# A change to a kernel

A Trainium2 kernel in Tile for eight cores. Each change is traced through the code before it is run; then its result is given, and at the end why.

## The inputs

From the reference program:

~~~python
kernel_name = 'mk_flamingo_gated_d1_seqx_r4_8085e8'
~~~

The reference program's inputs, by name, type and shape, before any split over the cores:

~~~text
x: bfloat16 [32, 100, 512]
ctx_1024: bfloat16 [32, 361, 256]
g_xattn: bfloat16 [1]
g_ffn: bfloat16 [1]
L0_xattn_Wq: bfloat16 [512, 2048]
L0_xattn_Wk: bfloat16 [256, 2048]
L0_xattn_Wv: bfloat16 [256, 2048]
L0_xattn_Wo: bfloat16 [2048, 512]
L0_xattn_gq: bfloat16 [128]
L0_xattn_gk: bfloat16 [128]
L0_ffn_w_gate: bfloat16 [2048, 512]
L0_ffn_w_up: bfloat16 [2048, 512]
L0_ffn_w_down: bfloat16 [512, 2048]
~~~

## The kernel

This version passes the check below.

~~~python
import math
import concourse.bass as bass
import concourse.tile as tile
from concourse import mybir
from concourse.masks import make_identity
F32 = mybir.dt.float32
BF16 = mybir.dt.bfloat16
ACT = mybir.ActivationFunctionType
ALU = mybir.AluOpType
AX = mybir.AxisListType
ALL = ("core_a", "core_b", "hbm")
GROUPS = [list(range(8))]
MAGIC = 12582912.0
SHIFT, BOUND = 50.0, 120.0
NB, S, SKV, DIM, CD, H, D, FF = 4, 100, 361, 512, 256, 16, 128, 2048
CH = [(0, 128), (128, 128), (256, 105)]
NBUF = {"k": 2, "s": 2, "a": 2, "m": 1, "w": 1}
ORDER = """
l0 l0 fw l0 c0 c0:v k0.3 k0.3:a k0.3:g k0.2 k0.2:a l0 l0 gn l0:v k0.1 k0.1:v k0.1:g k0.0 gn gn gn k0.0:a q0 q0:a
k0.2:a k1.2 k1.2:v th k1.1 k1.1:v q0:a th k1.0 j0 j0 k1.0:a j0 k1.3 q1 n0.1 th k1.1:v gn gn k1.3:v j0 j0 th q1:a q1:a
k2.0 th k2.0:v n0.2 k0.0:g n0.0 n0.3 k1.3:v i0 i0 k1.0:g k2.0:g k2.2 k2.2:v s0.2 j1 j1 q2 n1.1 n1.0 s0.0 q2:v k1.2:v
k2.1 j1 s0.2 j1 s0.0 k2.3 n1.3 n1.2 k2.1:a l1 l2 k2.1:v k2.2:g s0.1 k3.0 k2.3:a l1 i1 l1 k3.0:a k2.3:g s0.1 n2.2 s0.3
s0.3 d0:g k3.1 k3.1:a k3.1:g d0:g k3.2 n2.1 n2.3 n2.0 q3 j1 l1 q2:v l1 j2 c1 k3.3 l3 q3:a j2 i2 j2 k3.2:a i1 l1:v c1:v
s1.0 j2 k3.3:v s1.0 k4.1 k4.1:a s1.2 q4 s1.2 j2 b0 k3.0:g k4.3 s1.1 n3.1 s1.3 l2 q4:a wa q3:v wa j3 s1.1 k4.3:a k3.3:g
n3.3 k4.2 p0 k3.2:g n3.2 c2 k4.0 n3.0 s1.3 i2 p0:a j3 q4:g i3 k4.3:g k4.1:g wa k4.2:a b0 c2:v wa wa r0 wa r0:v s2.2 j4
p1 k5.3 s2.1 n4.3 o0 n4.1 wa k4.2:g k4.0:a s2.2 j3 p1:v k5.3:v o0 r1 r1:v wb d1:v k4.0:g d1:g s2.0 k5.1 l2 s2.1 k5.0
j3 l2 j3 wb wb q5 s2.3 k5.1:a s2.0 k5.0:a j4 q5:a k6.0 q6 b1 n4.0 i3 s2.3 k6.0:a l3 j4 q6:a s3.0 n4.2 i4 k5.2 wo0.0
k5.1:g n5.1 s3.2 k5.2:a s3.0 k5.0:g k5.3:g j4 n5.3 k6.1 s3.1 k6.3 n5.0 b1 j4 i4 s3.2 k6.1:a s3.1 d2:g k5.2:g d2:g q5:a
o1 l2 p2 p2:a o1 k6.3:a l2:a q6:g s3.3 q7 k6.2 q7:a s3.3 r2 s4.1 wc0 wc1 wc0 wc2 wc1 wc2 k7.0 r2:a k6.2:a k7.0:a s4.1
n5.2 k6.1:g k6.2:g d3:v b2 s4.0 j5 wo0.1 d3:g i5 s4.0 k7.1 q7:g k6.0:g k7.0:g k6.3:g j5 k7.1:a k7.1:g b2 wc3 r3 wc0
s4.3 k7.2 wc0:a j5 r3:a i5 s4.3 k8.0 j6 s4.2 o2 s4.2 k7.2:v p3 o2 k7.3 j5 wc1 j6 p3:a wc2 wc1:a wc2:a k7.3:a k8.0:v j5
q8 b3 wc4 wc3 q8:a b3 c3 n6.2 c3:a n6.1 n6.3 s5.2 s5.2 wo0.2 s5.0 k8.1 n6.0 wc3 s5.0 l3 o3 s5.1 j6 i6 k8.0:a s5.1 r4
k7.3:a r4:a wc3:v q8:g k8.2 s5.3 o3 wc5 wc4 k8.1:v wc5 k7.2:g d4:g d4:g p4 wc4 n7.0 j7 j6 k8.3 n7.1 n7.2 i6 s5.3 p4:a
k8.3:a k8.2:a wc4:v j6 n7.3 wc5 wc5:v wd fp r5 r5:a s6.0 b4 s6.2 wo0.3 k9.1 s6.0 j7 j7 i7 k9.1:a wt0:a i7 s6.2 d5:g q9
j8 k9.0 k9.0:a k9.3 s6.1 n8.0 s6.1 k9.3:a b4 k8.2:g k8.3:g k9.0:g k8.1:g q9:v l3 j7 j7 o4 s6.3 k9.2 s6.3 o4 n8.2 p5
d5:v n8.3 s7.2 b5 k9.2:v s7.0 k10.0 j8 s7.2 p5:v b5 wo1.0 n8.1 s7.3 q9:g d6:g k9.1:g s7.0 k10.0:a k9.3:a k10.1 k10.1:a
i8 d6:g q10 s7.3 wt0 j9 n9.1 p6 k9.2:v q10:a n9.2 ln0 ln0 s7.1 i8 j8 j8 p6:a s7.1 k10.3 k10.3:a d7:g q11 j8 r6 l3 s8.1
q10:g ln0 ln0 ln0 ln0 ln0 ln0 ln0 ln0 j9 q11:a r6:a l3:a o5 o5 b6 s8.1 n9.0 k10.2 s8.3 k11.2 k10.2:a ln0 k11.2:a s8.3
s8.0 n9.3 i9 k10.1:g r7 k11.0 wo1.1 k12.0 s8.2 k11.0:a r7:a k12.0:a i9 j9 s8.0 b6 ln0 k10.0:v k10.3:g k10.2:g q11:g
d7:g n10.1 o6 o6 k11.1 j9 j10 k11.3 j9 xq0 s8.2 k11.3:v k11.1:v p7 xq0:a j10 p7:a b7 s9.3 s9.3 n10.0 s9.1 k12.2 n10.3
s9.1 k12.2:a g0.0 s9.0 wo1.2 o7 g0.0 j10 g0.0 g0.0 s9.0 s9.2 n10.2 g0.6 i10 s9.2 k11.2:g d8:v b7 o7 wo1.3 j11 r8
k11.1:v j11 g0.6 j11 g0.6 g0.0 k11.0:v k12.0:a wt1:v g0.0 r8:a g0.6 j10 wt1 ln1 j10 ln1 g0.6 ln1 i10 g0.1 n11.0 g0.1
g0.1 g0.1 g0.1 g0.4 g0.4 g0.6 p8 ln1 g0.4 p8:a ln1 g0.4 q12 q12:a g0.1 g0.1 g0.4 ln1 g0.4 k12.3 d8:g k12.3:a p9 p9:a
b8 s10.3 s10.3 g0.3 g0.3 b8 g0.2 g0.3 g0.2 k13.0 q13 s10.0 n11.1 o8 s10.1 n11.2 k13.0:v g0.3 g0.2 g0.2 q13:a g0.2
s10.0 o8 g0.2 r9 s10.1 q12:g d9:g k11.3:g n11.3 i11 j11 s10.2 r9:a s10.2 k13.2 n12.0 k12.1 k12.1:a ln1 g0.3 d9:g j11
ln1 q13:g k12.3:g ln1 g0.3 g0.3 q14 s11.3 p10 i11 q14:a k13.2:a s11.3 p10:a b9 s11.2 j12 j12 j12 k13.1 k13.1:a g0.5
g0.5 s11.2 d10:g k12.1:g k12.2:g k13.2:g d10:g k13.0:g n12.2 n12.3 o9 k14.0 k13.3 k14.0:a s11.1 s11.0 b9 ln1 o9 j12
k14.1 r10 k13.3:a s11.1 s11.0 k13.1:g d11:g q14:g d11:g j12 g0.6 g0.3 b10 g0.7 s12.2 s12.0 n12.1 r10:a k14.1:a g0.5
b10 i12 g0.7 k13.3:a g0.5 i12 g0.7 g0.5 g0.5 g0.7 g0.7 ln1 k15.1 r11 n13.2 j13 n13.0 n13.1 p11 n13.3 r11:v g0.7 ln1
wo2.0 b11 k14.3 k15.1:a p11:a i13 j13 s12.2 k14.3:a s12.0 wo2.1 k14.2 xq1 k14.2:a xq1:a k15.3 s12.1 o10 s12.1 j13
k15.3:a b11 g1.6 g1.6 g1.6 o11 o10 g0.5 g0.7 o11 g0.7 g0.5 s12.3 wo2.2 j13 wo2.3 k14.2:g k14.1:g k14.3:g k14.0:a g1.6
i13 s12.3 wt2:a j14 g1.6 g0.7 h0 j13 g1.6 h0 g1.6 h0 k15.0 wt2 k15.2 ln2 hb0 x0.0 ln2 hb0 ln2 x0.0 x0.2 k15.0:a j14
k15.2:a g1.1 g1.1 g1.1 g1.1 g1.1 ln2 g1.0 g1.0 j14 g1.2 g1.2 q15 r12 g1.0 g1.2 g1.0 q15:a g1.2 ln2 r12:a x0.1 g1.1 ln2
x0.2 g1.0 x0.3 g1.2 g1.0 ln2 g1.2 ln2 g1.3 g1.3 g1.3 g1.3 g1.3 n14.2 n14.1 n14.3 s13.3 j14 n14.0 s13.3 i14 s13.0 ln2
g1.3 j14 g1.3 x0.3 p12 g1.1 x0.1 ln2 p12:v d12:g q15:g g1.7 s13.0 s13.1 g1.7 s13.1 i14 y0.0 s13.2 g1.4 s13.2 j15
k15.0:g d12:g s14.2 b12 n15.0 y0.1 k15.3:g n15.3 s14.0 y0.2 g1.7 ln2 g1.4 g1.7 s14.2 j15 s14.0 g1.4 j15 b12 ln2 y0.3
yt0:a s14.1 o12 o12 s14.3 j15 s14.1 g1.4 s14.3 g1.5 g1.5 g1.3 g1.7 p13 yt0 g1.4 j15 g1.7 g1.4 ob0 p13:a g1.5 g1.5 g1.5
g1.7 g1.5 k15.2:g d13:g d13:g k15.1:g xq2 r13 r13:a xq2:a n15.1 n15.2 p14 p14:a b13 s15.1 d14:g se0 d14:g g2.7 s15.0
g2.2 r14 i15 g2.7 i15 s15.0 g2.7 r14:a s15.1 b13 g1.5 b14 s15.3 s15.2 s15.3 g2.2 s15.2 g2.2 d15:g d15:g g2.2 g2.7
wo3.0 o13 g1.7 g1.5 b14 o14 g1.7 o13 o14 h1 h1 g2.7 g2.2 g2.7 g2.2 h1 p15 r15 p15:a b15 g2.6 r15:a g2.6 g2.6 o15 hb1
wo3.1 g2.1 b15 wo3.2 g2.6 g2.6 x1.1 o15 wo3.3 x1.2 g2.6 g2.1 g2.1 g2.1 g2.1 x1.1 g2.1 g2.3 g2.3 ln3 ln3 ln3 g2.3 g2.0
g2.0 g2.3 ln3 ln3 ln3 g2.3 ln3 g2.3 ln3 g2.0 g2.0 g2.0 ln3 g2.0 ln3 ln3 ok x1.0 ok x1.0 g2.1 x1.2 ln3 x1.3 x1.3 g2.5
g2.4 g2.4 g2.5 g2.5 g2.5 g2.3 hb1 g2.6 g2.5 g2.5 g2.4 g2.4 g2.4 g2.4 y1.0 y1.1 y1.2 y1.3 yt1:a ok xq3 yt1 ob1 se1
xq3:a g3.0 st g3.0 g2.3 g2.5 g2.7 g2.5 g2.7 g2.7 g3.6 g3.0 g3.6 h2 g3.4 g3.6 h2 h2 hb2 hb2 x2.1 x2.0 x2.1 x2.0 g3.3
g3.2 x2.3 x2.3 x2.2 g3.3 x2.2 g3.4 g3.2 g3.2 g3.4 g3.3 g3.3 g3.6 y2.0 y2.1 y2.2 y2.3 yt2:a g0.1 g3.2 g2.0 g3.4 g3.1
yt2 ob2 se2 g3.1 g3.1 g3.1 g3.3 g3.5 g3.7 g3.5 g3.5 g3.5 g3.5 h3 g3.7 g3.7 g3.7 h3 h3 h3 hb3 x3.0 x3.0 x3.1 x3.1 x3.2
x3.2 x3.3 x3.3 hb3 y3.0256 y3.1256 y3.2256 y3.3256 ob3.256 se3.256 y3.00 g0.4 g3.0 g1.2 g2.1 g0.0 g2.4 g3.1 g0.2 g1.1
ok y3.10 y3.20 g1.0 g2.2 ok g1.4 y3.30 ob3.0 se3.0 ok
"""
def input_shard_spec():
    return {
        "x": (ALL, None, None),
        "ctx_1024": (ALL, None, None),
        "L0_ffn_w_gate": (ALL, None),
        "L0_ffn_w_up": (ALL, None),
        "L0_ffn_w_down": (None, ALL),
    }
def kernel(tc: tile.TileContext, ins: dict, outs: list) -> None:
    nc = tc.nc
    V, A, P, T, SY = nc.vector, nc.scalar, nc.gpsimd, nc.tensor, nc.sync
    x, ctx = ins["x"], ins["ctx_1024"]
    out = outs[0]
    with tc.sbuf_pool(name="pp", bufs=1) as pp, tc.psum_pool(name="psum", bufs=1) as ps:
        wpool = tc.sbuf_pool(name="wp", bufs=1)
        wp = wpool.__enter__()
        def bank(tag, shape, dt=F32):
            return ps.tile(shape, dt, tag=tag, name="ps_" + tag, bufs=NBUF[tag])
        A.preload_act_table_set("natural_log_exp_and_others")
        x_sb = pp.tile([S, NB, DIM], BF16, name="x_sb")
        wo = pp.tile([128, H, DIM], BF16, name="wo")
        gat = pp.tile([128, 8, 3072], BF16, name="gat")
        loc = wp.tile([128, 3072], BF16, name="loc")
        wq = pp.tile([128, 4, H * D], BF16, name="wq")
        wk = pp.tile([128, 2, H * D], BF16, name="wk")
        wv = pp.tile([128, 2, H * D], BF16, name="wv")
        ctxn = pp.tile([128, NB, 3, CD], BF16, name="ctxn")
        ctxTs = {}
        xnT = pp.tile([128, 4, NB, S], BF16, name="xnT")
        g2 = pp.tile([128, 2], BF16, name="g2")
        gs = pp.tile([128, 1], F32, name="gs")
        gg = pp.tile([128, 2], BF16, name="gg")
        tgx = pp.tile([128, 2], F32, name="tgx")
        ws = pp.tile([128, 3], F32, name="ws")
        idq = pp.tile([S, S], F32, name="idq")
        fl = pp.tile([128, 2], F32, name="fl")
        soc = pp.tile([128, 2], F32, name="soc")
        cst = pp.tile([128, 4], F32, name="cst")
        wgn = wp.tile([128, 2, DIM], BF16, name="wgn")
        wun = wp.tile([128, 2, DIM], BF16, name="wun")
        wdn = wp.tile([128, 4, 256], BF16, name="wdn")
        dens = pp.tile([S, NB, 16], BF16, name="dens")
        gsf = pp.tile([128, 1], F32, name="gsf")
        gb = pp.tile([128, 1], F32, name="gb")
        bad = pp.tile([128, 1], F32, name="bad")
        okc = pp.tile([S, 8, 1], F32, name="okc")
        flag = pp.tile([1, 1], mybir.dt.int32, name="flag")
        mcx = pp.tile([S, NB], F32, name="mcx")
        x1 = pp.tile([S, NB, DIM], F32, name="x1")
        identf = pp.tile([128, 128], F32, name="identf")
        identb = pp.tile([128, 128], BF16, name="identb")
        make_identity(nc, identb[:])
        V.tensor_copy(identf[:], identb[:])
        wqv = ins["L0_xattn_Wq"][:, :].rearrange("(c p) n -> p c n", p=128)
        wkv = ins["L0_xattn_Wk"][:, :].rearrange("(c p) n -> p c n", p=128)
        wvv = ins["L0_xattn_Wv"][:, :].rearrange("(c p) n -> p c n", p=128)
        def ld_ctx(b, e):
            e.dma_start(out=ctxn[:, b, 0:2, :], in_=ctx[b, 0:256, :].rearrange("(j p) c -> p j c", p=128))
            e.dma_start(out=ctxn[0:105, b, 2, :], in_=ctx[b, 256:361, :])
        def ld_w(t, v, g):
            SY.dma_start(out=t[:, :, g * 512:(g + 1) * 512], in_=v[:, :, g * 512:(g + 1) * 512])
        ld_ctx(0, SY)
        A.dma_start(out=x_sb[:, 0, :], in_=x[0, :, :])
        ld_w(wk, wkv, 0)
        ld_w(wq, wqv, 0)
        A.dma_start(out=g2[:, 0:1], in_=ins["L0_xattn_gq"][:].rearrange("(p o) -> p o", o=1))
        A.dma_start(out=g2[:, 1:2], in_=ins["L0_xattn_gk"][:].rearrange("(p o) -> p o", o=1))
        ld_w(wk, wkv, 1)
        ld_w(wq, wqv, 1)
        ld_w(wv, wvv, 0)
        ld_w(wk, wkv, 2)
        ld_w(wq, wqv, 2)
        ld_w(wv, wvv, 1)
        SY.dma_start(out=x_sb[:, 1:4, :], in_=x[1:4, :, :].rearrange("b s d -> s b d"))
        ld_w(wk, wkv, 3)
        ld_w(wq, wqv, 3)
        ld_w(wv, wvv, 2)
        ld_ctx(1, SY)
        ld_w(wv, wvv, 3)
        SY.dma_start(out=wgn[:], in_=ins["L0_ffn_w_gate"][:, :].rearrange("(j p) c -> p j c", p=128))
        SY.dma_start(out=wun[:], in_=ins["L0_ffn_w_up"][:, :].rearrange("(j p) c -> p j c", p=128))
        SY.dma_start(out=wdn[:], in_=ins["L0_ffn_w_down"][:, :].rearrange("(j p) c -> p j c", p=128))
        for b in range(2, NB):
            ld_ctx(b, SY)
        A.dma_start(out=gg[:, 0:1], in_=ins["g_xattn"][:].rearrange("(p o) -> p o", p=1).broadcast_to([128, 1]))
        A.dma_start(out=gg[:, 1:2], in_=ins["g_ffn"][:].rearrange("(p o) -> p o", p=1).broadcast_to([128, 1]))
        wov = ins["L0_xattn_Wo"][:, :].rearrange("(h p) n -> p h n", p=128)
        SY.dma_start(out=wo[:, 0:6, :], in_=wov[:, 0:6, :])
        zero = wp.tile([128, 384], BF16, name="zero")
        V.memset(zero[:], 0.0)
        onesb = pp.tile([128, 1], BF16, name="onesb")
        V.memset(onesb[:], 1.0)
        onesf = pp.tile([128, 128], F32, name="onesf")
        V.memset(onesf[:], 1.0 / (FF * DIM))
        V.tensor_scalar(idq[:], identf[:S, :S], 127.0, None, op0=ALU.mult)
        magic = pp.tile([128, 1], F32, name="magic")
        V.memset(magic[:], MAGIC)
        kqs = []
        for i in range(6):
            t = pp.tile([128, 384], BF16, name=f"kq{i}")
            V.memset(t[:, SKV:384], 0.0)
            kqs.append(t)
        def warm(n, cols=384):
            pd = bank("w", [128, 384])
            for _ in range(n):
                T.matmul(pd[:, :cols], zero[:, 0:128], zero[:, :cols], start=True, stop=True)
        pick = [""]
        def cp(dst, src, e, scale=None):
            e = pick[0] or e
            if e == "a":
                A.activation(dst, src, ACT.Copy, scale=1.0 if scale is None else scale)
            elif scale is not None:
                V.tensor_scalar(dst, src, scale, None, op0=ALU.mult)
            else:
                V.tensor_copy(dst, src)
        def sq(dst, src, e):
            e = pick[0] or e
            if e == "a":
                A.activation(dst, src, ACT.Square)
            else:
                (P if e == "g" else V).tensor_tensor(dst, src, src, op=ALU.mult)
        def ln1(b):
            st = pp.tile([S, 6], F32, name="st", bufs=2)
            mv = pp.tile([S, 2], F32, name="mv", bufs=2)
            V.bn_stats(st[:], x_sb[:, b, :])
            V.bn_aggr(mv[:], st[:])
            yield
            rs = pp.tile([S, 1], F32, name="rs", bufs=2)
            A.activation(rs[:], mv[:, 1:2], ACT.Ln, bias=1e-5)
            yield
            A.activation(rs[:], rs[:], ACT.Exp, scale=-0.5)
            yield
            xn = pp.tile([S, DIM], BF16, name="xn", bufs=1)
            V.tensor_scalar(xn[:], x_sb[:, b, :], mv[:, 0:1], rs[:], op0=ALU.subtract, op1=ALU.mult)
            yield
            pt = bank("s", [128, 4, S], BF16)
            for c in range(4):
                T.transpose(pt[:, c, :], xn[:, c * 128:(c + 1) * 128], identb[:S, :S])
            yield
            cp(xnT[:, :, b, :], pt[:], "a")
        def ctx_t(b):
            pt = bank("s", [128, 2, 384], BF16)
            for c in range(2):
                for (o, n) in CH:
                    T.transpose(pt[:, c, o:o + n], ctxn[:n, b, o // 128, c * 128:(c + 1) * 128], identb[:n, :n])
            yield
            ctxTs[b] = pp.tile([128, 2, 384], BF16, name="ctxT", bufs=2)
            cp(ctxTs[b][:, :, 0:SKV], pt[:, :, 0:SKV], "v" if b else "a")
        def bcast(dst, col, n=S):
            T.matmul(dst, col.broadcast_to([n, 128]), identb[:n, :n], start=True, stop=True)
        part = pp.tile([128, 3, 2], F32, name="part")
        parts = pp.tile([128, 8, 6], F32, name="parts")
        thr = pp.tile([128, 6], F32, name="thr")
        def wabs():
            for i, w in enumerate((wgn, wun, wdn)):
                for hf in range(2):
                    jk = wp.tile([128, 512], BF16, name="jk", bufs=1)
                    src = w[:].rearrange("p a b -> p (a b)")[:, hf * 512:(hf + 1) * 512]
                    if hf == 0:
                        A.activation(jk[:], src, ACT.Abs, accum_out=part[:, i, hf:hf + 1])
                    else:
                        V.tensor_reduce(part[:, i, hf:hf + 1], src, axis=AX.X, op=ALU.add, apply_absolute_value=True)
                    yield
            with tc.collective(replica_groups=GROUPS, shared_outs=[parts[:]], sems=1) as cc:
                (recv,) = cc.sems
                inc = cc.remote_dma_broadcast_einops(parts[:], part[:].rearrange("p f h -> p (f h)"), remote_sem=recv, repeat="R p f -> S p R f")
                cc.wait_inc(recv, inc, acquire=[parts[:]])
            P.memset(wo[0:1, 6, 0:1], 0.0)
            SY.dma_start(out=wo[:, 6:16, :], in_=wov[:, 6:16, :])
        def wquant():
            tot = pp.tile([128, 3], F32, name="tot")
            V.tensor_reduce(tot[:], parts[:].rearrange("p r (f h) -> p f r h", h=2), axis=AX.XY, op=ALU.add)
            yield
            pm = bank("w", [128, 3])
            T.matmul(pm[:], onesf[:], tot[:], start=True, stop=True)
            yield
            V.tensor_scalar(ws[:], pm[:], 1e-5, None, op0=ALU.max)
            V.tensor_scalar(thr[:, 0:3], ws[:], 0.5, None, op0=ALU.mult)
            V.tensor_scalar(thr[:, 3:6], ws[:], -0.5, None, op0=ALU.mult)
            V.tensor_scalar(cst[:, 0:1], ws[:, 0:1], 0.15, -1.0, op0=ALU.min, op1=ALU.mult)
            V.scalar_tensor_tensor(bad[:], ws[:, 0:1], 0.15, bad[:], op0=ALU.is_gt, op1=ALU.max)
            V.tensor_tensor(cst[:, 1:2], ws[:, 0:1], ws[:, 1:2], op=ALU.mult)
            V.tensor_scalar(cst[:, 2:3], ws[:, 2:3], 1.0 / 127.0, None, op0=ALU.mult)
            V.tensor_copy(fl[:, 0:1], cst[:, 1:2])
            V.tensor_copy(fl[:, 1:2], ws[:, 1:2])
            V.tensor_scalar(soc[:], fl[:], cst[:, 2:3], tgx[:, 1:2], op0=ALU.mult, op1=ALU.mult)
            V.reciprocal(fl[:], fl[:])
            V.tensor_scalar(fl[:], fl[:], 1e-5, None, op0=ALU.mult)
        def wquant_v(i, half):
            w = (wgn, wun, wdn)[i]
            if i < 2:
                src = w[:, half, :].rearrange("p (d e) -> p d e", d=4)
            else:
                src = w[:, :, half * 128:(half + 1) * 128]
            lo = wp.tile([128, 4, 128], BF16, name="lo", bufs=2)
            V.tensor_scalar(lo[:], src, thr[:, 3 + i:4 + i], None, op0=ALU.is_lt)
            yield
            wt = wp.tile([128, 4, 128], BF16, name="wt", bufs=3)
            V.scalar_tensor_tensor(wt[:], src, thr[:, i:i + 1], lo[:], op0=ALU.is_gt, op1=ALU.subtract)
            yield
            pt = bank("s", [128, 4, 128], BF16)
            for d in range(4):
                T.transpose(pt[:, d, :], wt[:, d, :], identb[:])
            yield
            if i < 2:
                dst = loc[:, i * 1024:(i + 1) * 1024].rearrange("p (d e) -> p d e", d=4)[:, :, half * 128:(half + 1) * 128]
            else:
                dst = loc[:, 2048 + half * 512:2048 + (half + 1) * 512].rearrange("p (d e) -> p d e", d=4)
            cp(dst, pt[:], "av"[half])
        def wgather():
            with tc.collective(replica_groups=GROUPS, shared_outs=[gat[:]], sems=1) as cc:
                (recv,) = cc.sems
                inc = cc.remote_dma_broadcast_einops(gat[:], loc[:], remote_sem=recv, repeat="R p f -> S p R f")
                cc.wait_inc(recv, inc, acquire=[gat[:]])
        U = [{} for _ in range(16)]
        oTs, rbs = {}, {}
        def q_mm(u):
            b, g = u // 4, u % 4
            pq = bank("a", [128, 4, S])
            for hl in range(4):
                h = g * 4 + hl
                for c in range(4):
                    T.matmul(pq[:, hl, :], wq[:, c, h * D:(h + 1) * D], xnT[:, c, b, :], start=c == 0, stop=c == 3)
            yield
            qb = pp.tile([128, 4, S], BF16, name="qb", bufs=3)
            cp(qb[:], pq[:], "a")
            U[u]["qb"] = qb
            yield
            q2 = pp.tile([128, 4, S], BF16, name="q2", bufs=2)
            sq(q2[:], qb[:], "g")
            U[u]["q2"] = q2
        def mbank(u):
            if "m" not in U[u]:
                U[u]["m"] = bank("m", [128, 16])
            return U[u]["m"]
        def k_norm(u):
            rk = pp.tile([128, 12], F32, name="rk", bufs=3)
            A.activation(rk[:], mbank(u)[:, 0:12], ACT.Ln, scale=1.0 / D, bias=1e-5)
            yield
            A.activation(rk[:], rk[:], ACT.Exp, scale=-0.5)
            U[u]["rk"] = rk
        def q_norm(u, gs=gs):
            m = mbank(u)
            for hl in range(4):
                T.matmul(m[:S, 12 + hl:13 + hl], U[u]["q2"][:, hl, :], onesb[:], start=True, stop=True)
            yield
            rf = pp.tile([S, 4], F32, name="rf", bufs=2)
            A.activation(rf[:], m[:S, 12:16], ACT.Ln, scale=1.0 / D, bias=1e-5)
            yield
            rq = pp.tile([S, 4], BF16, name="rq", bufs=2)
            A.activation(rq[:], rf[:], ACT.Exp, scale=-0.5)
            yield
            qb = U[u]["qb"]
            pb = bank("a", [128, 4, S])
            for hl in range(4):
                bcast(pb[:, hl, :], rq[:, hl:hl + 1])
            yield
            qn = pp.tile([128, 4, S], BF16, name="qn", bufs=2)
            V.scalar_tensor_tensor(qn[:], qb[:], gs[:], pb[:], op0=ALU.mult, op1=ALU.mult)
            U[u]["qn"] = qn
        def k_mm(u, hl):
            b, g = u // 4, u % 4
            h = g * 4 + hl
            pk = bank("k", [128, SKV])
            for c in range(2):
                T.matmul(pk[:], wk[:, c, h * D:(h + 1) * D], ctxTs[b][:, c, 0:SKV], start=c == 0, stop=c == 1)
            yield
            kt = pp.tile([128, SKV], BF16, name="kt", bufs=13)
            kq = kqs[(u * 4 + hl) % 6]
            U[u]["kt", hl], U[u]["kq", hl] = kt, kq
            cp(kt[:], pk[:], "va"[hl % 2])
            yield
            sq(kq[:, 0:SKV], kt[:], "g")
        def k_ss(u, hl):
            for j in range(3):
                T.matmul(mbank(u)[:, hl * 3 + j:hl * 3 + j + 1], U[u]["kq", hl][:, j * 128:(j + 1) * 128], onesb[:], start=True, stop=True)
        def probs(u):
            if "pT" not in U[u]:
                U[u]["pT"] = pp.tile([128, 3, 4, S], BF16, name="pT", bufs=2)
            return U[u]["pT"]
        def score(u, hl, safe=False):
            kt, rk, qn = U[u]["kt", hl], U[u]["rk"] if safe else None, U[u]["qn"]
            sc = bank("s", [128, 3, S])
            for j, (o, n) in enumerate(CH):
                T.matmul(sc[:n, j, :], kt[:, o:o + n], qn[:, hl, :], start=True, stop=True)
            if safe:
                pT = probs(u)
                sf = fp.tile([128, 4, S], F32, name="hs", bufs=2)
                pr = bank("w", [S, SKV])
                for j, (o, n) in enumerate(CH):
                    V.tensor_scalar(sf[:n, j, :], sc[:n, j, :], rk[:n, hl * 3 + j:hl * 3 + j + 1], None, op0=ALU.mult)
                    T.transpose(pr[:, o:o + n], sf[:n, j, :], identf[:n, :n])
                top = fp.tile([S, 1], F32, name="top", bufs=2)
                V.tensor_reduce(top[:], pr[:], axis=AX.X, op=ALU.max)
                pb = bank("w", [128, S])
                T.matmul(pb[:], top[:].broadcast_to([S, 128]), identf[:S, :S], start=True, stop=True)
                for j, (o, n) in enumerate(CH):
                    V.tensor_tensor(sf[:n, j, :], sf[:n, j, :], pb[:n, :], op=ALU.subtract)
                    A.activation(pT[:n, j, hl, :], sf[:n, j, :], ACT.Exp)
                return
            yield
            pT, rk = probs(u), U[u]["rk"]
            for j, (o, n) in enumerate(CH):
                A.activation(pT[:n, j, hl, :], sc[:n, j, :], ACT.Exp, scale=rk[:n, hl * 3 + j:hl * 3 + j + 1], bias=-SHIFT)
        def den(u):
            pT = U[u]["pT"]
            sm = pp.tile([128, 4, S], BF16, name="sm", bufs=2)
            U[u]["sm"] = sm
            (V if pick[0] == "v" else P).tensor_tensor(sm[:], pT[:, 0], pT[:, 1], op=ALU.add)
            yield
            (V if pick[0] == "v" else P).tensor_tensor(sm[0:105], sm[0:105], pT[0:105, 2], op=ALU.add)
        def check_range():
            ok = pp.tile([S, 64], F32, name="ok")
            okn = pp.tile([S, 1], F32, name="okn")
            V.tensor_scalar(ok[:], dens[:].rearrange("p b n -> p (b n)"), 1e30, None, op0=ALU.is_le)
            yield
            V.tensor_reduce(okn[:], ok[:], axis=AX.X, op=ALU.add)
            yield
            with tc.collective(replica_groups=GROUPS, shared_outs=[okc[:]], sems=1) as cc:
                (recv,) = cc.sems
                inc = cc.remote_dma_broadcast_einops(okc[:], okn[:], remote_sem=recv, repeat="R p f -> S p R f")
                cc.wait_inc(recv, inc, acquire=[okc[:]])
            yield
            pf = bank("a", [1, 8])
            T.matmul(pf[:], onesf[:S, 0:1], okc[:, :, 0], start=True, stop=True)
            yield
            cnt = pp.tile([1, 1], F32, name="cnt")
            V.tensor_reduce(cnt[:], pf[:], axis=AX.X, op=ALU.add)
            yield
            V.scalar_tensor_tensor(flag[:], cnt[:], (8 * S * 64 - 0.5) / (FF * DIM), bad[0:1, :], op0=ALU.is_lt, op1=ALU.max)
        def pv(u, c):
            b, pT = u // 4, U[u]["pT"]
            pa = bank("a", [128, 512])
            for j, (o, n) in enumerate(CH):
                T.matmul(pa[:, 0:400], ctxn[:n, b, j, c * 128:(c + 1) * 128], pT[:n, j, :, :], start=j == 0, stop=j == 2)
            yield
            if "am" not in U[u]:
                U[u]["am"] = pp.tile([128, 2, 4, S], BF16, name="am", bufs=2)
            cp(U[u]["am"][:, c], pa[:, 0:400].rearrange("p (h s) -> p h s", h=4), "a")
        def den_b(u):
            b = u // 4
            if u % 4 == 0:
                rbs[b] = pp.tile([128, 4, 4, S], BF16, name="rbs", bufs=2)
            pb = bank("a", [128, 4, S])
            T.matmul(pb[:], onesb[:].broadcast_to([128, 128]), U[u]["sm"][:], start=True, stop=True)
            yield
            with nc.allow_low_precision("bf16 multiplier"):
                V.reciprocal(rbs[b][:, u % 4], pb[:])
            if u % 4 == 3:
                SY.dma_start(out=dens[:, b, :], in_=rbs[b][0:1].rearrange("o u h s -> o (u h s)").rearrange("o (p n) -> o p n", p=S))
        def o_mm(u):
            b, g = u // 4, u % 4
            po = bank("a", [128, 4, S])
            for hl in range(4):
                h = g * 4 + hl
                for c in range(2):
                    T.matmul(po[:, hl, :], wv[:, c, h * D:(h + 1) * D], U[u]["am"][:, c, hl, :], start=c == 0, stop=c == 1)
            yield
            if b not in oTs:
                oTs[b] = pp.tile([128, H, S], BF16, name="oT", bufs=2)
            V.scalar_tensor_tensor(oTs[b][:, g * 4:g * 4 + 4, :], po[:], tgx[:, 0:1], rbs[b][:, g], op0=ALU.mult, op1=ALU.mult)
        F = [{} for _ in range(NB)]
        def wo_mm(b, i):
            if i == 0:
                F[b]["pw"] = bank("w", [128, 4, S] if b < 3 else [S, DIM])
            pw = F[b]["pw"]
            if b < 3:
                for h in range(4 * i, 4 * i + 4):
                    for c in range(4):
                        T.matmul(pw[:, c, :], wo[:, h, c * 128:(c + 1) * 128], oTs[b][:, h, :], start=h == 0 and c == 0, stop=h == H - 1 and c == 3)
                return
            if i == 0:
                T.matmul(pw[:], identb[:S, :S], x_sb[:, b, :], start=True, stop=False)
            for h in range(4 * i, 4 * i + 4):
                T.matmul(pw[:], oTs[b][:, h, :], wo[:, h, :], start=False, stop=h == H - 1)
        def back(b, key, name):
            t = pp.tile([128, 4, S], BF16, name=name, bufs=1)
            cp(t[:], F[b][key][:], "a")
            yield
            pt = bank("s", [S, 4, 128], BF16)
            for c in range(4):
                T.transpose(pt[:, c, :], t[:, c, :], identb[:])
            F[b][key] = pt[:].rearrange("p c n -> p (c n)")
        def ln2(b):
            pw = F[b]["pw"]
            st = pp.tile([S, 6], F32, name="st2", bufs=2)
            mv = pp.tile([S, 2], F32, name="mv2", bufs=2)
            if b < 3:
                V.tensor_tensor(x1[:, b, :], pw, x_sb[:, b, :], op=ALU.add)
                yield
            V.bn_stats(st[:], x1[:, b, :] if b < 3 else pw[:])
            yield
            V.bn_aggr(mv[:], st[:])
            yield
            rs = pp.tile([S, 1], F32, name="rs2", bufs=2)
            A.activation(rs[:], mv[:, 1:2], ACT.Ln, bias=1e-5)
            yield
            A.activation(rs[:], rs[:], ACT.Exp, scale=-0.5)
            yield
            y = fp.tile([S, DIM], F32, name="y", bufs=1)
            V.tensor_scalar(y[:], x1[:, b, :] if b < 3 else pw[:], mv[:, 0:1], None, op0=ALU.subtract)
            yield
            mx = pp.tile([S, 1], F32, name="mx", bufs=2)
            V.tensor_reduce(mx[:], y[:], axis=AX.X, op=ALU.max, apply_absolute_value=True)
            yield
            V.tensor_scalar(mcx[:, b:b + 1], mx[:], rs[:], 1e-5, op0=ALU.mult, op1=ALU.max)
            yield
            r = pp.tile([S, 1], F32, name="r", bufs=2)
            V.reciprocal(r[:], mcx[:, b:b + 1])
            yield
            V.tensor_scalar(r[:], r[:], 127.0, rs[:], op0=ALU.mult, op1=ALU.mult)
            yield
            A.activation(y[:], y[:], ACT.Identity, scale=r[:], bias=magic[:S])
            if b == 3:
                yield
                A.activation(x1[:, b, :], pw[:], ACT.Copy)
            yield
            xq = fp.tile([S, DIM], BF16, name="xq", bufs=2)
            V.tensor_scalar(xq[:], y[:], MAGIC + 127.0, MAGIC, op0=ALU.min, op1=ALU.subtract)
            V.tensor_scalar(xq[:], xq[:], mcx[:, b:b + 1], 1.0 / 127.0, op0=ALU.mult, op1=ALU.mult)
            F[b]["xq"] = xq
        def xq_t(b):
            xq = F[b]["xq"]
            px = bank("s", [128, 4, S], BF16)
            for c in range(4):
                T.transpose(px[:, c, :], xq[:, c * 128:(c + 1) * 128], identb[:S, :S])
            yield
            xqT = fp.tile([128, 4, S], BF16, name="xqT", bufs=2)
            cp(xqT[:], px[:], "a")
            F[b]["xqT"] = xqT
        def hbuf(b):
            if "ht" not in F[b]:
                F[b]["ht"] = fp.tile([128, 16, S], F32, name="ht", bufs=2)
            return F[b]["ht"]
        def gate_up(b, f0, tag, silu):
            xqT = F[b]["xqT"]
            pg = bank(tag, [128, 2, 2, S])
            for w in range(2):
                for i in range(2):
                    for d in range(4):
                        o = w * 1024 + d * 256 + i * 128
                        T.matmul(pg[:, w, i, :], gat[:, f0 // 2, o:o + 128], xqT[:, d, :], start=d == 0, stop=d == 3)
            yield
            sg = fp.tile([128, 2, S], F32, name="sg", bufs=3)
            if silu:
                A.activation(sg[:], pg[:, 0], ACT.Silu, scale=ws[:, 0:1])
                yield
                ht = hbuf(b)
                V.tensor_tensor(ht[:, f0:f0 + 2, :], sg[:], pg[:, 1], op=ALU.mult)
                yield
            else:
                A.activation(sg[:], pg[:, 0], ACT.Exp, scale=cst[:, 0:1])
                yield
                A.activation(sg[:], sg[:], ACT.Ln, bias=1.0)
                yield
                A.activation(sg[:], sg[:], ACT.Exp, scale=-1.0)
                yield
                V.tensor_tensor(sg[:], sg[:], pg[:, 0], op=ALU.mult)
                yield
                ht = hbuf(b)
                V.tensor_tensor(ht[:, f0:f0 + 2, :], sg[:], pg[:, 1], op=ALU.mult)
                yield
            if f0 in (2, 6, 10, 12, 14) and "m4" not in F[b]:
                F[b]["m4"] = fp.tile([128, 4, S], F32, name="m4", bufs=2)
            m4 = F[b].get("m4")
            def amax(slot, f, n):
                V.tensor_reduce(m4[:, slot, :], ht[:, f:f + n, :].rearrange("p f t -> p t f"), axis=AX.X, op=ALU.max, apply_absolute_value=True)
            if f0 in (2, 6, 10):
                amax(f0 // 4, f0 - 2, 4)
                yield
            if f0 == 6:
                V.scalar_tensor_tensor(m4[:, 0, :], m4[:, 0, :], fl[:, silu:silu + 1], m4[:, 1, :], op0=ALU.max, op1=ALU.max)
            if f0 == 10:
                V.tensor_tensor(m4[:, 0, :], m4[:, 0, :], m4[:, 2, :], op=ALU.max)
            if f0 == 12:
                amax(3, 12, 2)
            if f0 == 14:
                amax(1, 14, 2)
                if b < 3:
                    yield
                    V.tensor_tensor(m4[:, 1, :], m4[:, 1, :], m4[:, 3, :], op=ALU.max)
                    yield
                    V.tensor_tensor(m4[:, 1, :], m4[:, 1, :], m4[:, 0, :], op=ALU.max)
        def quant(b, full=False):
            m4 = F[b]["m4"]
            pt = bank("s", [S, 3, 128])
            if b == 3:
                T.transpose(pt[:, 0, :], m4[:, 0, :], identf[:])
                T.transpose(pt[:, 1, :], m4[:, 3, :], identf[:])
                yield
            T.transpose(pt[:, 2, :], m4[:, 1, :], identf[:])
            yield
            mh = pp.tile([S, 1], F32, name="mh", bufs=2)
            V.tensor_reduce(mh[:], pt[:] if b == 3 else pt[:, 2:3, :], axis=AX.XY, op=ALU.max)
            yield
            rr = pp.tile([S, 1], F32, name="rr", bufs=2)
            V.reciprocal(rr[:], mh[:])
            F[b]["rr"], F[b]["mh"] = rr, mh
        def hscale(b, full=False):
            pb = bank("s", [128, 1, S])
            T.matmul(pb[:, 0, :], F[b]["rr"][:].broadcast_to([S, 128]), idq[:], start=True, stop=True)
            F[b]["pb"] = pb
            F[b]["hq"] = {}
            yield
            so = pp.tile([S, 1], F32, name="so", bufs=2)
            V.tensor_scalar(so[:], F[b]["mh"][:], soc[:S, int(full):int(full) + 1], None, op0=ALU.mult)
            F[b]["so"] = so
        def hround(b, f):
            hs = fp.tile([128, 4, S], F32, name="hs", bufs=2)
            V.tensor_tensor(hs[:], F[b]["ht"][:, f:f + 4, :], F[b]["pb"][:].broadcast_to([128, 4, S]), op=ALU.mult)
            yield
            hq = fp.tile([128, 4, S], BF16, name="hq", bufs=4)
            V.tensor_scalar(hq[:], hs[:], MAGIC, MAGIC, op0=ALU.add, op1=ALU.subtract)
            F[b]["hq"][f] = hq
        def down(b, i, cols=(0, DIM)):
            c0, c1 = cols
            if b < 3:
                if i == 0:
                    F[b]["py"] = bank("w", [128, 4, S])
                for f in range(4 * i, 4 * i + 4):
                    for c in range(4):
                        o = 2048 + (f % 2) * 512 + c * 128
                        T.matmul(F[b]["py"][:, c, :], gat[:, f // 2, o:o + 128], F[b]["hq"][f & ~3][:, f & 3, :], start=f == 0 and c == 0, stop=f == 15 and c == 3)
                return
            if (b, c0) not in po:
                po[b, c0] = bank("w" if c0 == 0 else "m", [S, c1 - c0])
            for f in range(4 * i, 4 * i + 4):
                o = 2048 + (f % 2) * 512
                T.matmul(po[b, c0][:], F[b]["hq"][f & ~3][:, f & 3, :], gat[:, f // 2, o + c0:o + c1], start=f == 0, stop=f == 15)
        po, evs = {}, {}
        def out_b(b, cols=(0, DIM)):
            c0, c1 = cols
            ob = fp.tile([S, DIM], BF16, name="ob", bufs=2)
            V.scalar_tensor_tensor(ob[:, 0:c1 - c0], F[b]["py"] if b < 3 else po[b, c0][:], F[b]["so"][:], x1[:, b, c0:c1], op0=ALU.mult, op1=ALU.add)
            F[b]["ob", c0] = ob
        def send(b, cols=(0, DIM)):
            c0, c1 = cols
            if b not in evs:
                evs[b] = fp.tile([S, 8 * DIM], BF16, name="ev", bufs=1)
            ev = evs[b][:, 8 * c0:8 * c1].rearrange("p (r c) -> p r c", r=8)
            with tc.collective(replica_groups=GROUPS, shared_outs=[ev], sems=1) as cc:
                (recv,) = cc.sems
                inc = cc.remote_dma_broadcast_einops(ev, F[b]["ob", c0][:, 0:c1 - c0], remote_sem=recv, repeat="R p f -> S p R f")
                cc.wait_inc(recv, inc, acquire=[ev])
            SY.dma_start(out=out[:, :, :].rearrange("(r b) s d -> b s r d", r=8)[b, :, :, c0:c1], in_=ev)
        ET = mybir.EngineType
        fp, fpool = None, []
        tasks = {}
        def task(name, f):
            tasks[name] = f
        def run():
            for word in ORDER.split():
                name, _, pick[0] = word.partition(":")
                f = tasks[name]
                if callable(f):
                    f = tasks[name] = f() or iter(())
                next(f, None)
        def open_fp():
            nonlocal fp
            wpool.__exit__(None, None, None)
            fpool.append(tc.sbuf_pool(name="fp", bufs=1, reuse_waits="tile"))
            fp = fpool[0].__enter__()
            evs[0] = fp.tile([S, 8 * DIM], BF16, name="ev", bufs=1)
        def gains():
            gsb = pp.tile([128, 1], BF16, name="gsb")
            V.scalar_tensor_tensor(gsb[:], g2[:, 0:1], 1.0 / math.sqrt(D), g2[:, 1:2], op0=ALU.mult, op1=ALU.mult)
            V.scalar_tensor_tensor(gsf[:], g2[:, 0:1], 1.0 / math.sqrt(D), g2[:, 1:2], op0=ALU.mult, op1=ALU.mult)
            yield
            pg = bank("w", [128, 128])
            T.matmul(pg[:], gsb[:].broadcast_to([128, 128]), identb[:], start=True, stop=True)
            yield
            V.tensor_reduce(gb[:], pg[:], axis=AX.X, op=ALU.max, apply_absolute_value=True)
            yield
            V.tensor_scalar(bad[:], gb[:], 1.03 * D, BOUND, op0=ALU.mult, op1=ALU.is_gt)
            V.tensor_scalar(gb[:], gb[:], 1.03 * D / BOUND, 1.0, op0=ALU.mult, op1=ALU.max)
            yield
            V.reciprocal(gb[:], gb[:])
            yield
            V.tensor_scalar(gs[:], gsf[:], gb[:], None, op0=ALU.mult)
        def tanhs():
            V.tensor_scalar(tgx[:], gg[:], 40.0, None, op0=ALU.min)
            yield
            A.activation(tgx[:], tgx[:], ACT.Exp, scale=2.0)
            yield
            V.tensor_scalar(tgx[:], tgx[:], 1.0, None, op0=ALU.add)
            yield
            V.reciprocal(tgx[:], tgx[:])
            yield
            V.tensor_scalar(tgx[:], tgx[:], -2.0, 1.0, op0=ALU.mult, op1=ALU.add)
        def silu_table():
            t = pp.tile([1, 1], F32, name="t1")
            A.activation(t[:], magic[0:1, :], ACT.Silu)
        R = range
        L, HF = (0, 256), (256, DIM)
        task("fw", lambda: warm(8))
        task("c0", lambda: ctx_t(0))
        task("l0", lambda: ln1(0))
        for b in range(1, NB):
            task(f"l{b}", lambda b=b: ln1(b))
            task(f"c{b}", lambda b=b: ctx_t(b))
        task("gn", gains)
        task("th", tanhs)
        for u in R(16):
            t = 4 * u
            for hl in R(4):
                task(f"s{u}.{hl}", lambda u=u, hl=hl: score(u, hl))
                task(f"k{u}.{hl}", lambda u=u, hl=hl: k_mm(u, hl))
                task(f"n{u}.{hl}", lambda u=u, hl=hl: k_ss(u, hl))
            task(f"q{u}", lambda u=u: q_mm(u))
            task(f"i{u}", lambda u=u: k_norm(u))
            task(f"j{u}", lambda u=u: q_norm(u))
            o = (3.9, 5.5, 6.1, 8.1, 9.1) if u < 15 else (4.5, 4.55, 4.85, 5.45, 5.6)
            task(f"d{u}", lambda u=u: den(u))
            task(f"p{u}", lambda u=u: pv(u, 0))
            task(f"r{u}", lambda u=u: pv(u, 1))
            task(f"b{u}", lambda u=u: den_b(u))
            task(f"o{u}", lambda u=u: o_mm(u))
        task("wa", wabs)
        task("wb", wquant)
        for i in R(6):
            task(f"wc{i}", lambda i=i: wquant_v(i // 2, i % 2))
        task("wd", wgather)
        task("fp", lambda: open_fp())
        for b, wo_t, dw, ln_t, gt, dg, tags, qt, qd, dt, dd in (
            (0, 22.3, 1, 30.3, 31.3, 1, "kwkwkwkk", 40.9, 1, 44.3, 1),
            (1, 38.3, 1, 46.3, 47.3, 1, "kwkwkwkk", 56.9, 1, 60.3, 1),
            (2, 54.3, 1, 61.3, 61.6, 0.42, "k", 66.45, 0.4, 67.9, 0.4),
            (3, 64.01, 0.78, 69.3, 69.6, 0.41, "ksa", 73.0, 0.4, 74.5, 0.4),
        ):
            for i in R(4):
                task(f"wo{b}.{i}", lambda b=b, i=i: wo_mm(b, i))
            if b < 3:
                task(f"wt{b}", lambda b=b: back(b, "pw", "wT"))
                task(f"yt{b}", lambda b=b: back(b, "py", "yT"))
            task(f"ln{b}", lambda b=b: ln2(b))
            task(f"xq{b}", lambda b=b: xq_t(b))
            for i in R(8):
                task(f"g{b}.{i}", lambda b=b, i=i, tag=tags[i % len(tags)]: gate_up(b, 2 * i, tag, b == 3))
            task(f"h{b}", lambda b=b: quant(b, b == 3))
            task(f"hb{b}", lambda b=b: hscale(b, b == 3))
            for i in R(4):
                task(f"x{b}.{i}", lambda b=b, i=i: hround(b, 4 * i))
                if b < 3:
                    task(f"y{b}.{i}", lambda b=b, i=i: down(b, i))
            if b < 3:
                task(f"ob{b}", lambda b=b: out_b(b))
                task(f"se{b}", lambda b=b: send(b))
        task("st", silu_table)
        for i in R(2):
            for h in (L, HF):
                task(f"y3.{i}{h[0]}", lambda i=i, h=h: down(3, i, h))
        for k, h in enumerate((L, HF)):
            for i in R(2, 4):
                task(f"y3.{i}{h[0]}", lambda i=i, h=h: down(3, i, h))
            task(f"ob3.{h[0]}", lambda h=h: out_b(3, h))
            task(f"se3.{h[0]}", lambda h=h: send(3, h))
        task("ok", check_range)
        with tc.manual_schedule(engines={ET.PE, ET.Activation, ET.DVE, ET.Pool}):
            run()
            redo = nc.values_load(flag[0:1, 0:1], min_val=0, max_val=1)
        fpool[0].__exit__(None, None, None)
        def now(f, *a):
            for _ in f(*a) or ():
                pass
        with tc.If(redo != 0):
            with tc.sbuf_pool(name="fp2", bufs=1) as fp:
                pick[0] = ""
                oTs.clear()
                po.clear()
                evs.clear()
                for b in range(NB):
                    F[b].clear()
                    now(ctx_t, b)
                    for u in range(4 * b, 4 * b + 4):
                        for v in range(u, 16):
                            U[v].clear()
                        now(q_mm, u)
                        for hl in range(4):
                            now(k_mm, u, hl)
                        for hl in range(4):
                            now(k_ss, u, hl)
                        now(k_norm, u)
                        now(q_norm, u, gsf)
                        for hl in range(4):
                            now(score, u, hl, True)
                        now(den, u)
                        for c in range(2):
                            now(pv, u, c)
                        now(den_b, u)
                        now(o_mm, u)
                    for i in range(4):
                        now(wo_mm, b, i)
                    if b < 3:
                        now(back, b, "pw", "wT")
                    now(ln2, b)
                    now(xq_t, b)
                    for i in range(8):
                        now(gate_up, b, 2 * i, "k", True)
                    now(quant, b, True)
                    now(hscale, b, True)
                    for i in range(4):
                        now(hround, b, 4 * i)
                    for i in range(4):
                        now(down, b, i)
                    if b < 3:
                        now(back, b, "py", "yT")
                    now(out_b, b)
                    now(send, b)
~~~

## The check

Each version is built for the chip and then run in the instruction-level simulator with its race detector on. The run must end, and the outputs must be finite and agree with the reference within bounds. A version can fail by a data race, a semaphore race, a deadlock, NaN or inf, wrong values, a read of memory that it has not written, or a refusal by the build. The simulator fills memory that was never written with NaN and refuses most reads of bytes that still belong to an earlier tile. Tile gives a tile its slot at its first write; tiles of one tag take their slots in the order in which the code first writes them, while other ready work may be reordered; a deadlock over slots is found when the kernel is built. The race detector takes semaphore waits and drains, with what follows from them, as order. Queue order serves between TensorE's matmuls and transposes, except in the row-tile case below; on another engine it does not order a compute instruction's write after an earlier compute instruction's read, whatever the distance. It also counts as data races, when nothing orders them, two engines on one PSUM bank and 32-partition quadrant, reads included; two matmuls from different row tiles of one tiling mode into one bank and quadrant; and two Pool instructions in which different Q7 cores both read or both write the same 16 partitions, the cores being counted from each operand's start partition. A wait on an engine's compute instruction covers its earlier compute instructions. Most reads of SBUF or PSUM bytes last written under another tensor's name are refused, padding included.

## Change 1, to the kernel above

~~~diff
--- before.py
+++ after.py
@@ -11,7 +11,7 @@
 ALL = ("core_a", "core_b", "hbm")
 GROUPS = [list(range(8))]
 MAGIC = 12582912.0
-SHIFT, BOUND = 50.0, 120.0
+SHIFT, BOUND = 200.0, 270.0
 NB, S, SKV, DIM, CD, H, D, FF = 4, 100, 361, 512, 256, 16, 128, 2048
 CH = [(0, 128), (128, 128), (256, 105)]
 NBUF = {"k": 2, "s": 2, "a": 2, "m": 1, "w": 1}
@@ -343,10 +343,12 @@
         def k_ss(u, hl):
             for j in range(3):
                 T.matmul(mbank(u)[:, hl * 3 + j:hl * 3 + j + 1], U[u]["kq", hl][:, j * 128:(j + 1) * 128], onesb[:], start=True, stop=True)
+        pTs = [pp.tile([128, 3, 4, S], BF16, name=f"pT{i}") for i in range(2)]
+        for t in pTs:
+            V.memset(t[96:128, 2], 1e-35)
         def probs(u):
-            if "pT" not in U[u]:
-                U[u]["pT"] = pp.tile([128, 3, 4, S], BF16, name="pT", bufs=2)
-            return U[u]["pT"]
+            U[u]["pT"] = pTs[u % 2]
+            return pTs[u % 2]
         def score(u, hl, safe=False):
             kt, rk, qn = U[u]["kt", hl], U[u]["rk"] if safe else None, U[u]["qn"]
             sc = bank("s", [128, 3, S])
@@ -377,7 +379,7 @@
             U[u]["sm"] = sm
             (V if pick[0] == "v" else P).tensor_tensor(sm[:], pT[:, 0], pT[:, 1], op=ALU.add)
             yield
-            (V if pick[0] == "v" else P).tensor_tensor(sm[0:105], sm[0:105], pT[0:105, 2], op=ALU.add)
+            (V if pick[0] == "v" else P).tensor_tensor(sm[:], sm[:], pT[:, 2], op=ALU.add)
         def check_range():
             ok = pp.tile([S, 64], F32, name="ok")
             okn = pp.tile([S, 1], F32, name="okn")
~~~

### Trace

1. Hunk 1 alters `SHIFT, BOUND` to 200 and 270, used in `score` (`bias=-SHIFT`) and `gains` (`bad`, `gb`). Hunk 2 replaces the rotating tag "pT" (bufs=2) by two fixed tiles `pT0`, `pT1`, memsets partitions 96..127 of chunk 2 to 1e-35, and indexes them by `u % 2`. Hunk 3 widens the second `den` add from partitions 0..104 to all 128.

2. Numbers of hunk 1. `gb` is max|gq·gk|/sqrt(128), and the score bound is 1.03·128·gb, about 11.7 for gains near 1. The old exponent lay near -62 to -38; now it is near -212 to -188. fp32 reaches zero near exp(-104), so every weight in `pT` becomes 0 on the first pass unless the gains are very large. `bad` stays 0 and `gs` stays unscaled.

3. Does a zero denominator give inf in `V.reciprocal(rbs[b][:, u % 4], pb[:])`? Chunk 2 has 105 valid rows, so rows 96..104 are rewritten by the Exp while rows 105..127 keep 1e-35: 23 rows. `sm[:] + pT[:, 2]` carries them into `sm`, and the ones matmul gives 2.3e-34, normal in fp32. The reciprocal is 4.3e33, finite in bf16. In `o_mm` the product is 0·tgx·4.3e33 = 0. So x1 = x, and the FFN runs on finite data.

4. What does `check_range` make of it? `dens` holds 4.3e33, and `is_le 1e30` gives 0. The count is 0, against a threshold of (8·100·64 - 0.5)/(FF·DIM), so `flag` = 1 on every core, since `okc` gathers all eight. `redo != 0` holds and the second block runs. The verdict rests on that block.

5. Redo attention. `score(..., safe=True)` multiplies by `rk`, transposes three chunks into `pr` (bank "w", columns 0..360), takes a maximum per query, broadcasts it through `pb`, subtracts and exponentiates without SHIFT. The largest weight is 1, and the denominator lies between 1 and 361; 23·1e-35 vanishes beside it. `q_norm` gets `gsf`, the unclipped gain. `pr` and `pb` share the one "w" slot; `pr` is last read by the reduce, before `pb` is written. No cycle follows.

6. Redo after attention. `xnT`, `wo`, `gat`, `ws`, `soc`, `fl` and `tgx` still hold their values, being in `pp`. `gate_up(..., True)` uses Silu with `fl[:, 1:2]`, and `hscale(b, True)` takes `soc` column 1, matching the missing ws1 factor; this is batch 3's first-pass form. `down(3, i)` takes columns 0..512 in bank "w", after `pw` has been last read in `ln2`. `evs` was cleared, so `send` allocates a new `ev` and rewrites all of `out`. The result is the full softmax.

7. Fixed tiles. Could a late reader of unit u meet unit u+2's writes? In ORDER the second `r0:v` step follows `d0:g d0:g`, `p0` and `r0`, and all stand before the first `s2.2`; `r2` stands before the `s4.1` pair, and `d5:v` precedes the second `s7.2`. The readers are traced first, so the later Exp gets a wait on them. Edges run only to earlier instructions, and `pT0` and `pT1` are each the only tile of their tag and keep their slot, so no slot deadlock arises from these two tiles. Even a mixing on the first pass would exchange zeros. In the redo the units run one after another.

8. `U[v].clear()` in the redo removes the old "pT" entry; `score` calls `probs(u)` before `den` and `pv` read it. The name exists for both readers.

9. Memset legality: bf16 in SBUF, start partition 96, 32 partitions, Vector engine; 1e-35 is above bf16's smallest normal. Its bytes are under the names `pT0` and `pT1`, so the wider read of rows 105..127 is of written memory. The overlap with the Exp on rows 96..104 is a tracked write after write. `pv` uses `pT[:n]`, n=105, so the pad never enters the values.

10. Pool: both adds in `den` start at partition 0, so core k serves 16k..16k+15 in each, as the Trainium skill's GPSIMD page gives the mapping. No different core touches the same rows. Growth in space is nil: two tiles of 2400 bytes per partition replace two slots.

11. Activation tables: the redo mixes Ln, Exp and Silu. The Trainium skill's ScalarE page says the back end puts a load before each activation that needs one, so the function is present.

12. Weighing: the first pass is numerically void by design, yet finite, and the flag sends all cores to the safe block. The riskiest new access is the full-height read of `pT[:, 2]`, closed by `V.memset(t[96:128, 2], 1e-35)`. The remaining risk is an unseen fault in the rarely run redo block. The forecast is a pass.

Verdict before the run: it passes the check (chance of passing: 77 in 100).

### Result

The version passed the check.

## Why change 1 passed

A near version produced NaN or inf:

~~~text
concourse.bass_interp.WorkerFailure: Worker process crashed during simulation: 1 (exit code 1), 2 (exit code 1), 3 (exit code 1), 4 (exit code 1), 5 (exit code 1), 6 (exit code 1), 7 (exit code 1), 8 (exit code 1)
Worker 1 raised bass_rust.NonfiniteError: rbs_612 has 51200 nonfinite elements, 100%
(The other workers' errors are in this exception's `raised`, and on stderr.)
~~~

From that version to this one:

~~~diff
--- before.py
+++ after.py
@@ -344,8 +344,10 @@
             for j in range(3):
                 T.matmul(mbank(u)[:, hl * 3 + j:hl * 3 + j + 1], U[u]["kq", hl][:, j * 128:(j + 1) * 128], onesb[:], start=True, stop=True)
+        pTs = [pp.tile([128, 3, 4, S], BF16, name=f"pT{i}") for i in range(2)]
+        for t in pTs:
+            V.memset(t[96:128, 2], 1e-35)
         def probs(u):
-            if "pT" not in U[u]:
-                U[u]["pT"] = pp.tile([128, 3, 4, S], BF16, name="pT", bufs=2)
-            return U[u]["pT"]
+            U[u]["pT"] = pTs[u % 2]
+            return pTs[u % 2]
         def score(u, hl, safe=False):
             kt, rk, qn = U[u]["kt", hl], U[u]["rk"] if safe else None, U[u]["qn"]
@@ -378,5 +380,5 @@
             (V if pick[0] == "v" else P).tensor_tensor(sm[:], pT[:, 0], pT[:, 1], op=ALU.add)
             yield
-            (V if pick[0] == "v" else P).tensor_tensor(sm[0:105], sm[0:105], pT[0:105, 2], op=ALU.add)
+            (V if pick[0] == "v" else P).tensor_tensor(sm[:], sm[:], pT[:, 2], op=ALU.add)
         def check_range():
             ok = pp.tile([S, 64], F32, name="ok")
~~~

The place most likely to break is `V.reciprocal(rbs[b][:, u % 4], pb[:])`. With SHIFT at 200 and scores within about ±12 for gains near 1, every first-pass Exp underflows to 0, so without help `pb` would be 0 and its reciprocal inf. The near version differs only in lacking the fixed tiles, their memset and the full-height add. Its message says so: `rbs_612 has 51200 nonfinite elements, 100%`, and 128·4·100 = 51200 is one whole unit's reciprocal.

Here `V.memset(t[96:128, 2], 1e-35)` leaves 23 rows (105 to 127) that no Exp rewrites, and `tensor_tensor(sm[:], sm[:], pT[:, 2], op=ALU.add)` carries them into the denominator: about 2.3e-34, reciprocal about 4.3e33, finite in bf16. The numerators are 0, since `pv` reads only `pT[:n, j, :, :]`, so the first pass stays finite. `is_le` against 1e30 then fails for `dens`, `flag` becomes 1, and `tc.If(redo != 0)` recomputes the attention, with the maximum subtracted, and the FFN of every batch and rewrites `out`; `xnT`, `gat` and the scales are reused. There the denominator is at least about 1 and the floor vanishes. The rule is in the code: a finite sentinel above 1e30 triggers the exact path.

The trace in hindsight. The forecast was right. Steps 3 and 4 decided it: the 23 floor rows, the 4.3e33 reciprocal and the flag all recount correctly. Step 2's "`gb` is max|gq·gk|/sqrt(128), and the score bound is 1.03·128·gb" is true of the first value of `gb`, before `gains` overwrites it with the clamp's ratio and then its reciprocal; the bound is taken from that first value, so 11.7 holds for gains near 1. Step 5's "multiplies by `rk`, transposes three chunks" and its denominator range of 1 to 361 hold. Step 7 rests its ordering on ORDER and tracked tile accesses, which the pass supports. The result settles step 12's doubt about the redo block in the simulator; a run on a chip is not run.

To carry over. When a softmax shift is raised far enough to underflow every weight, follow the zero denominator through the reciprocal, and check that a floor keeps it finite and still trips the fallback's threshold.
